# A change to a kernel

A Trainium2 kernel in Tile. Each change is traced through the code before it is run; then its result is given, and at the end why.

## The inputs

From the reference program:

~~~python
kernel_name = 'mk_gnn_resnorm_d1_gnn_r8_4d5555'
~~~

The reference program's inputs, by name, type and shape:

~~~text
x: float32 [12500, 128]
src: int32 [200000]
dst: int32 [200000]
edge_type_9: int32 [200000]
L0_gnn_W_msg: float32 [128, 128]
L0_gnn_b_msg: float32 [128]
L0_gnn_edge_embed: float32 [9, 128]
L0_gnn_W_ih: float32 [384, 128]
L0_gnn_W_hh: float32 [384, 128]
L0_gnn_b_ih: float32 [384]
L0_gnn_b_hh: float32 [384]
~~~

## The kernel

This version passes the check below. Lines that stand in the diff are not repeated here, as marked.

~~~python
import math
from contextlib import ExitStack
import numpy as np
import concourse.bass as bass
import concourse.tile as tile
from concourse import mybir
from concourse._compat import with_exitstack
F32 = mybir.dt.float32
F32R = mybir.dt.float32r
BF = mybir.dt.bfloat16
F16 = mybir.dt.float16
I32 = mybir.dt.int32
AF = mybir.ActivationFunctionType
OP = mybir.AluOpType
AX = mybir.AxisListType
PSUM = bass.MemoryType.PSUM
DRAM = bass.MemoryType.DRAM
N, E, H, NT = 12500, 200000, 128, 9
P = 128
NB = (N + P - 1) // P
CH = 256
NCHUNK = (N + CH - 1) // CH
ROWS = (E + P - 1) // P
FAR = 30000
# ... lines 25 to 83 stand in the diff
    c97 = [consts.tile([97, CH], F32R, name=f"c97_{i}") for i in range(2)]
# ... lines 85 to 90 stand in the diff
        wih = pool.tile([P, 3 * H], F32, name="wih")
        for a, b in ((0, 2), (1, 0), (2, 1)):
            S.dma_start(out=wih[:, a * H:(a + 1) * H], in_=W_ihT[:, b * H:(b + 1) * H])
        S.dma_start(out=whh, in_=W_hhT)
        bm = pool.tile([P, 1], F32, name="bm")
        S.dma_start(out=bm, in_=b_msgT)
        em = pool.tile([P, NT], F32, name="em")
        S.dma_start(out=em, in_=embT)
        bi = pool.tile([1, 2, 512], F32, name="bi")
        V.memset(bi, 0.0)
# ... lines 101 to 112 stand in the diff
        V.tensor_copy(r97, zero)
        V.tensor_copy(r97[:NT, :3 * H], pc[:NT, :3 * H])
        V.tensor_tensor(r97[32:32 + NT, :3 * H], pc[:NT, :3 * H], r97[:NT, :3 * H].bitcast(F32), op=OP.subtract)
        bs = pool.tile([1, 512], F32, name="bs")
        V.tensor_tensor(bs, bi[:, 0], bi[:, 1], op=OP.add)
        V.tensor_copy(r97[64:65], bs)
        V.tensor_tensor(r97[96:97], bs, r97[64:65].bitcast(F32), op=OP.subtract)
        V.memset(zero[64:65, :CH], 1.0)
# ... lines 121 to 154 stand in the diff
        nodes = min(CH, N - n0)
        nb = len(blocks)
# ... lines 157 to 299 stand in the diff
        with tc.tile_pool(name="gs", bufs=1) as gs, tc.tile_pool(name="gw", bufs=2) as gw, \
# ... lines 301 to 306 stand in the diff
            V.memset(ca[96:97], 1.0)
            with tc.For_i(0, ROWS) as i:
                ed = gw.tile([P, 3], I32, name="ed", tag="ed")
                S.dma_start(out=ed, in_=rec[bass.ds(i, 1)].rearrange("a e k -> (a e) k"))
                ef = gw.tile([P, 2], F32, name="ef", tag="ef")
                V.tensor_copy(ef[:, 0:1], ed[:, 0:1])
                V.tensor_scalar(ef[:, 1:2], ed[:, 2:3], 0.0, float(NT - 1), op0=OP.max, op1=OP.min)
                rows = gw.tile([P, H], F32, name="grow", tag="grow")
                G.indirect_dma_start(out=rows, out_offset=None, in_=x,
                                     in_offset=bass.IndirectOffsetOnAxis(ap=ed[:, 1:2], axis=0))
                eq = gw.tile([P, NT], F32, name="geq", tag="geq")
                V.tensor_scalar(eq, iota32[:, :NT], ef[:, 1:2], None, op0=OP.is_equal)
# ... lines 319 to 325 stand in the diff
                    p2 = gp.tile([P, 512], F32, name="p2", tag="p2")
                    T.matmul(p2[:NT, :w], eq, oh[:, :w], start=True, stop=True)
                    V.tensor_tensor(ca[:NT, k:k + w], ca[:NT, k:k + w], p2[:NT, :w], op=OP.add)
            V.tensor_copy(ca[32:32 + NT], ca[:NT])
# ... lines 330 to 336 stand in the diff
    nc = build(arrays)
    r = _run(nc, [arrays], core_ids=[0])
    return r.results[0]["out_0_dram"]
def lay_out(v):
    c = np.ascontiguousarray
    rec = np.zeros((EROWS * P, 3), np.int32)
    rec[:, 0] = FAR
    rec[:E, 0] = v["dst"]
    rec[:E, 1] = v["src"]
    rec[:E, 2] = v["edge_type_9"]
    dst = c(rec[:ROWS * P, 0])
    g = "L0_gnn_"
    return {f"in_{k}_dram": a for k, a in {
        "x": c(v["x"]),
        "xT": c(v["x"].T),
        "rec": rec.reshape(EROWS, P, 3),
        "dst_rows": dst.reshape(ROWS, P),
        "dst_first": c(dst[::P]),
        "slots": slot_table(),
        "W_msg": c(v[g + "W_msg"]),
        "b_msgT": c(v[g + "b_msg"].reshape(H, 1)),
        "embT": c(v[g + "edge_embed"].T),
        "W_ihT": c(v[g + "W_ih"].T),
        "W_hhT": c(v[g + "W_hh"].T),
        "b_ih": c(v[g + "b_ih"].reshape(1, 3 * H)),
        "b_hh": c(v[g + "b_hh"].reshape(1, 3 * H)),
    }.items()}
def build(arrays):
    import concourse.bacc as _bacc
    nc = _bacc.Bacc("TRN2", target_bir_lowering=False, num_devices=1)
    args = [nc.dram_tensor(k, a.shape, mybir.dt.from_np(a.dtype), kind="ExternalInput").ap() for k, a in arrays.items()]
    args.append(nc.dram_tensor("out_0_dram", (N, H), F32, kind="ExternalOutput").ap())
    with tile.TileContext(nc) as tc:
        body(tc, *args)
    return nc
~~~

## The check

Each version is built for the chip and then run in the instruction-level simulator with its race detector on. The run must end, and the outputs must be finite and agree with the reference within bounds. A version can fail by a data race, a semaphore race, a deadlock, NaN or inf, wrong values, a read of memory that it has not written, or a refusal by the build. The simulator fills memory that was never written with NaN and refuses most reads of bytes that still belong to an earlier tile. Tile gives a tile its slot at its first write; tiles of one tag take their slots in the order in which the code first writes them, while other ready work may be reordered; a deadlock over slots is found when the kernel is built. The race detector takes semaphore waits and drains, with what follows from them, as order. Queue order serves between TensorE's matmuls and transposes, except in the row-tile case below; on another engine it does not order a compute instruction's write after an earlier compute instruction's read, whatever the distance. It also counts as data races, when nothing orders them, two engines on one PSUM bank and 32-partition quadrant, reads included; two matmuls from different row tiles of one tiling mode into one bank and quadrant; and two Pool instructions in which different Q7 cores both read or both write the same 16 partitions, the cores being counted from each operand's start partition. A wait on an engine's compute instruction covers its earlier compute instructions. Most reads of SBUF or PSUM bytes last written under another tensor's name are refused, padding included.

## Change 1, to the kernel above

~~~diff
--- before.py
+++ after.py
@@ -25,59 +25,102 @@
 EPS = 1e-5
 Z = 5.0
 SEG = 20000
+DENSE = 3072
+COLS = 5
+DIRECT = 48
 def _mu(a, b):
     return E * (math.sqrt(b / N) - math.sqrt(a / N))
 def _up(m):
-    return m + Z * math.sqrt(m) + 4
+    return m + Z * math.sqrt(m) + Z * Z / 6
 def _dn(m):
-    return m - Z * math.sqrt(m) - 4
+    return m - Z * math.sqrt(m) - Z * Z / 6
+def _tiles(m):
+    return math.ceil(_up(m) / P)
 def plan_gather(n0):
+    last = n0
+    while _tiles(_mu(last, N)) > P or _mu(last, N) > SEG:
+        last += 1
+    t = _tiles(_mu(last, N))
+    back = []
+    for i in range(t):
+        hi = N - 1
+        while hi > last and _up(_mu(hi, N)) <= P * i:
+            hi -= 1
+        lo = last
+        while lo < hi and _dn(_mu(lo + 1, N)) >= P * (i + 1):
+            lo += 1
+        back.append((None, E - P * (i + 1), lo, hi - lo + 1))
+    back.reverse()
     slots, s = [], n0
-    while s < N:
+    parts = math.ceil(_mu(n0, last) / SEG) or 1
+    size = _mu(n0, last) / parts
+    while s < last:
         e = s + 1
-        while e < N and _mu(s, e + 1) <= SEG:
+        while e < last and _mu(s, e + 1) <= size * 1.02:
             e += 1
-        tiles = math.ceil(_up(_mu(s, e)) / P)
-        for i in range(tiles):
+        for i in range(_tiles(_mu(s, e))):
             lo = s
             while lo < e - 1 and _up(_mu(s, lo + 1)) <= P * i:
                 lo += 1
             hi = e - 1
             while hi > lo and _dn(_mu(s, hi)) >= P * (i + 1):
                 hi -= 1
-            slots.append((s, i, lo, hi - lo + 1))
+            slots.append((s, P * i, lo, hi - lo + 1))
         s = e
-    return slots
-SLOTS = plan_gather(0)
-NG = (len(SLOTS) + P - 1) // P
-WMAX = max(w for _, _, _, w in SLOTS)
-EROWS = ROWS + max(i for _, i, _, _ in SLOTS) + 2
+    return back, slots
+def plan_dense(n0, n1):
+    best = {n0: (0.0, None)}
+    for n in range(n0, n1):
+        for w in range(1, min(COLS, n1 - n) + 1):
+            t = _tiles(_mu(n, n + w))
+            if w > 1 and t > 2:
+                break
+            cost = best[n][0] + t * (330 + w * 66)
+            if n + w not in best or cost < best[n + w][0]:
+                best[n + w] = cost, (n, w, t)
+    windows, n = [], n1
+    while n > n0:
+        windows.append(best[n][1])
+        n = windows[-1][0]
+    return windows[::-1]
+def batches(windows):
+    out = []
+    for w in windows:
+        if not out or sum(x[1] for x in out[-1]) + w[1] > COLS:
+            out.append([])
+        out[-1].append(w)
+    return out
+BACK, FORW = plan_gather(DENSE)
+WIN = [plan_dense(b * P, (b + 1) * P) for b in range(DENSE // P)]
+DSLOT = [(n, P * i, n, w) for b in WIN for n, w, t in b for i in range(t)]
+assert max(t for b in WIN for _, _, t in b) * P <= 2048
+NGF = (len(FORW) + P - 1) // P
+NGD = (len(DSLOT) + P - 1) // P
+WMAX = max(s[3] for s in BACK + FORW)
+EROWS = ROWS + max(s[1] for s in FORW + DSLOT) // P + 2
 def slot_table():
-    t = np.zeros((P, 3, NG), np.float32)
-    for k, (s, i, lo, w) in enumerate(SLOTS):
-        t[k % P, :, k // P] = s, P * i, lo
+    t = np.zeros((P, 3, 1 + NGF + NGD), np.float32)
+    for g0, slots in ((0, BACK), (1, FORW), (1 + NGF, DSLOT)):
+        for k, (s, off, lo, w) in enumerate(slots):
+            t[k % P, :, g0 + k // P] = s or 0, off, lo
     return t
 @with_exitstack
 def body(ctx, tc, x, xT, rec, dst_rows, dst_first, slots, W_msg, b_msgT, embT, W_ihT, W_hhT, b_ih, b_hh, out):
     nc = tc.nc
     V, A, T, G, S = nc.vector, nc.scalar, nc.tensor, nc.gpsimd, nc.sync
+    rec_flat = rec.rearrange("r e k -> (r e k)")
     consts = ctx.enter_context(tc.tile_pool(name="consts", bufs=1))
     dram = ctx.enter_context(tc.tile_pool(name="dram", bufs=1, space=DRAM))
     table = dram.tile([N, 3 * H], BF, name="table")
-    iota_i = consts.tile([P, 512], I32, name="iota_i")
-    G.iota(iota_i, pattern=[[1, 512]], base=0, channel_multiplier=0)
-    part_i = consts.tile([P, P], I32, name="part_i")
-    G.iota(part_i, pattern=[[1, P]], base=0, channel_multiplier=-1)
-    iota16 = consts.tile([P, 512], F16, name="iota16")
-    V.tensor_copy(iota16, iota_i)
-    iota32 = consts.tile([P, 512], F32, name="iota32")
-    V.tensor_copy(iota32, iota_i)
+    iota16 = consts.tile([P, NB * COLS], F16, name="iota16")
+    G.iota(iota16, pattern=[[1, NB * COLS]], base=0, channel_multiplier=0, allow_small_or_imprecise_dtypes=True)
+    iota32 = consts.tile([P, P], F32, name="iota32")
+    G.iota(iota32, pattern=[[1, P]], base=0, channel_multiplier=0, allow_small_or_imprecise_dtypes=True)
     ident = consts.tile([P, P], F32, name="ident")
-    V.tensor_scalar(ident, part_i, 0.0, None, op0=OP.is_equal)
-    mhalf = consts.tile([P, 2], F32, name="mhalf")
-    V.memset(mhalf, -0.5)
-    zrow = consts.tile([1, 512], BF, name="zrow")
-    V.memset(zrow, 0.0)
+    G.iota(ident, pattern=[[1, P]], base=0, channel_multiplier=-1, allow_small_or_imprecise_dtypes=True)
+    V.tensor_scalar(ident, ident, 0.0, None, op0=OP.is_equal)
+    zeros = consts.tile([P, 512], BF, name="zeros")
+    V.memset(zeros, 0.0)
     wfold = consts.tile([P, 3 * H], F32, name="wfold")
     whh = consts.tile([P, 3 * H], F32, name="whh")
     r97 = consts.tile([97, 512], F32R, name="r97")
@@ -85,6 +128,7 @@
     csum = consts.tile([NT, NCHUNK], F32, name="csum")
     ones9 = consts.tile([NT, 1], F32, name="ones9")
     V.memset(ones9, 1.0)
+    flag = consts.tile([1, 1], I32, name="flag")
     def weights(pool, ps):
         wm = pool.tile([P, H], F32, name="wm")
         S.dma_start(out=wm, in_=W_msg)
@@ -101,12 +145,12 @@
         for a, b in ((0, 2), (1, 0), (2, 1)):
             S.dma_start(out=bi[:, 0, a * H:(a + 1) * H], in_=b_ih[:, b * H:(b + 1) * H])
         S.dma_start(out=bi[:, 1, H:], in_=b_hh)
-        pf = ps.tile([P, 512], F32, name="acc", tag="acc")
+        pf = ps.tile([P, 512], F32, name="g", tag="g")
         T.matmul(pf[:, :3 * H], wm, wih, start=True, stop=True)
         V.tensor_copy(wfold, pf[:, :3 * H])
         emb = pool.tile([P, NT], F32, name="emb")
         V.tensor_scalar(emb, em, bm, None, op0=OP.add)
-        pc = ps.tile([P, 512], F32, name="acc", tag="acc")
+        pc = ps.tile([P, 512], F32, name="g", tag="g")
         T.matmul(pc[:NT, :3 * H], emb, wih, start=True, stop=True)
         zero = pool.tile([97, 512], F32, name="zero")
         V.memset(zero, 0.0)
@@ -121,34 +165,24 @@
         V.memset(zero[96:97, :CH], 1.0)
         for c in c97:
             V.tensor_copy(c, zero[:, :CH])
-    def build_table(pool, tmp):
-        step = 14
-        for c in range(0, NB, step):
-            nb = min(step, NB - c)
-            full = min(nb, N // P - c)
-            rest = N - (c + full) * P if full < nb else 0
-            xc = tmp.tile([P, step, H], F32, name="xc", tag="xc")
-            xp = pool.tile([P, step, 3, H], BF, name="xp", tag="xp")
-            rr = tmp.tile([P, step, H], F32, name="rr", tag="rr")
-            def move(n, p, f, b0):
-                rows = slice((c + b0) * P, (c + b0) * P + n * p)
-                f(xc[:p, b0:b0 + n], x[rows].rearrange("(b p) f -> p b f", p=p))
-            def store(n, p, b0):
-                rows = slice((c + b0) * P, (c + b0) * P + n * p)
-                S.dma_start(out=table[rows].rearrange("(b p) f -> p b f", p=p),
-                            in_=xp[:p, b0:b0 + n].rearrange("p b k f -> p b (k f)"))
-            move(full, P, lambda o, i: S.dma_start(out=o, in_=i), 0)
-            if rest:
-                move(1, rest, lambda o, i: S.dma_start(out=o, in_=i), full)
-            for p, b0, b1 in ((P, 0, full), (rest, full, nb)):
-                if p and b1 > b0:
-                    A.activation(xp[:p, b0:b1, 0], xc[:p, b0:b1], AF.Copy)
-                    V.tensor_tensor(rr[:p, b0:b1], xc[:p, b0:b1], xp[:p, b0:b1, 0], op=OP.subtract)
-                    A.activation(xp[:p, b0:b1, 1], rr[:p, b0:b1], AF.Copy)
-                    V.tensor_tensor(xp[:p, b0:b1, 2], rr[:p, b0:b1], xp[:p, b0:b1, 1], op=OP.subtract)
-            store(full, P, 0)
-            if rest:
-                store(1, rest, full)
+    def split(xp, tmp):
+        step = 7
+        full = N // P
+        V.memset(xp[:, full:], 0.0)
+        for c in list(range(0, full, step)) + [full]:
+            nb = min(step, full - c) or 1
+            p = P if c < full else N - full * P
+            rows = slice(c * P, c * P + nb * p)
+            xc = tmp.tile([P, step, H], F32, name="xc", tag="xc")[:p, :nb]
+            rr = tmp.tile([P, step, H], F32, name="rr", tag="rr")[:p, :nb]
+            part = [xp[:p, c:c + nb, k * H:(k + 1) * H] for k in range(3)]
+            S.dma_start(out=xc, in_=x[rows].rearrange("(b p) f -> p b f", p=p))
+            A.activation(part[0], xc, AF.Copy)
+            V.tensor_tensor(rr, xc, part[0], op=OP.subtract)
+            A.activation(part[1], rr, AF.Copy)
+            V.tensor_tensor(part[2], rr, part[1], op=OP.subtract)
+            S.dma_start(out=table[rows].rearrange("(b p) f -> p b f", p=p), in_=xp[:p, c:c + nb])
+            yield
     def gru(st, cc, cr, k, work, ps, tag):
         n0 = k * CH
         blocks = [(b, min(P, N - n0 - b * P)) for b in range(CH // P) if n0 + b * P < N]
@@ -157,143 +191,329 @@
         xt = work.tile([P, CH], F32, name="xt", tag="xt")
         S.dma_start(out=xt[:, :nodes], in_=xT[:, n0:n0 + nodes])
         xn = work.tile([P, nb, H], F32, name="xn", tag="xn")
-        if nodes % P:
-            V.memset(xn[:, nb - 1], 0.0)
-        for b, p in blocks:
-            S.dma_start(out=xn[:p, b], in_=x[n0 + b * P:n0 + b * P + p])
         rz = work.tile([P, nb, 2 * H], F32, name="rz", tag="rz")
         t = work.tile([P, nb, H], F32, name="t", tag="t")
         if nodes % P:
-            V.memset(rz[:, nb - 1], 0.0)
-            V.memset(t[:, nb - 1], 0.0)
+            for y in (xn, rz, t):
+                V.memset(y[:, nb - 1], 0.0)
+        for b, p in blocks:
+            S.dma_start(out=xn[:p, b], in_=x[n0 + b * P:n0 + b * P + p])
         for b, p in blocks:
             g = ps.tile([P, 512], F32, name="g", tag=tag)
             c = slice(b * P, b * P + p)
             T.matmul(g[:p], cc[:, c], cr, start=True, stop=False)
             T.matmul(g[:p, H:], xt[:, c], whh, start=False, stop=False)
+            yield 870
             T.matmul(g[:p, :3 * H], st[:, c], wfold, start=False, stop=True)
             A.activation(rz[:p, b], g[:p, H:3 * H], AF.Sigmoid)
             V.tensor_tensor(t[:p, b], rz[:p, b, :H], g[:p, 3 * H:], op=OP.mult)
             V.tensor_tensor(t[:p, b], t[:p, b], g[:p, :H], op=OP.add)
-        n = work.tile([P, nb, H], F32, name="n", tag="n")
-        A.activation(n, t, AF.Tanh)
+            yield 650
+        A.activation(t, t, AF.Tanh)
         d = work.tile([P, nb, H], F32, name="d", tag="d")
-        V.tensor_tensor(d, xn, n, op=OP.subtract)
+        V.tensor_tensor(d, xn, t, op=OP.subtract)
         V.tensor_tensor(d, d, rz[:, :, H:], op=OP.mult)
-        V.tensor_tensor(n, n, xn, op=OP.add)
-        V.tensor_tensor(d, d, n, op=OP.add)
+        V.tensor_tensor(t, t, xn, op=OP.add)
+        V.tensor_tensor(d, d, t, op=OP.add)
         st6 = work.tile([P, nb, 6], F32, name="st6", tag="st6")
         mv = work.tile([P, nb, 2], F32, name="mv", tag="mv")
         for b, p in blocks:
             V.bn_stats(st6[:, b], d[:, b])
             V.bn_aggr(mv[:, b], st6[:, b])
-        rs = work.tile([P, nb, 1], F32, name="rs", tag="rs")
-        V.tensor_scalar(rs, mv[:, :, 1:2], EPS, None, op0=OP.add)
-        G.tensor_tensor(rs, rs, mhalf[:, :nb, None], op=OP.pow)
-        y = work.tile([P, nb, H], F32, name="y", tag="y")
+        v = work.tile([P, 3, nb], F32, name="v", tag="v")
+        V.tensor_scalar(v[:, 0], mv[:, :, 1], EPS, None, op0=OP.add)
+        V.tensor_scalar(v[:, 1].bitcast(I32), v[:, 0].bitcast(I32), -0.5, float(0x5F3759DF), op0=OP.mult, op1=OP.add)
+        for _ in range(4):
+            V.tensor_tensor(v[:, 2], v[:, 1], v[:, 1], op=OP.mult)
+            V.scalar_tensor_tensor(v[:, 2], v[:, 2], -0.5, v[:, 0], op0=OP.mult, op1=OP.mult)
+            V.scalar_tensor_tensor(v[:, 1], v[:, 2], 1.5, v[:, 1], op0=OP.add, op1=OP.mult)
         for b, p in blocks:
-            V.tensor_scalar(y[:p, b], d[:p, b], mv[:p, b, 0:1], rs[:p, b], op0=OP.subtract, op1=OP.mult)
-            S.dma_start(out=out[n0 + b * P:n0 + b * P + p], in_=y[:p, b])
+            V.tensor_scalar(d[:p, b], d[:p, b], mv[:p, b, 0:1], v[:p, 1, b:b + 1], op0=OP.subtract, op1=OP.mult)
+            S.dma_start(out=out[n0 + b * P:n0 + b * P + p], in_=d[:p, b])
+        yield 0
     with ExitStack() as fast:
         def pool(name, bufs, **kw):
             return fast.enter_context(tc.tile_pool(name=name, bufs=bufs, **kw))
-        acc = pool("acc", 3, space=PSUM)
-        gps = pool("gps", 2, space=PSUM)
-        tps = pool("tps", 2, space=PSUM)
-        prep = pool("prep", 1)
-        tmp = pool("tmp", 2)
-        gath = pool("gath", 16)
+        hps = pool("hps", 2, space=PSUM)
+        pps = pool("pps", 2, space=PSUM)
+        acc = pool("acc", 2, space=PSUM)
+        gps = pool("gps", 1, space=PSUM)
+        tps = pool("tps", 1, space=PSUM)
+        keep = pool("keep", 1)
+        prep = pool("prep", 2)
+        tmp = pool("tmp", 1)
+        gath = pool("gath", 12)
         oneh = pool("oneh", 4)
         work = pool("work", 2)
-        first = prep.tile([P, ROWS], I32, name="first")
-        S.dma_start(out=first, in_=bass.AP(tensor=dst_first.tensor, offset=dst_first.offset, ap=[[0, P], [1, ROWS]]))
-        tab = prep.tile([P, 3, NG], F32, name="tab")
-        S.dma_start(out=tab, in_=slots)
-        srcs, rels, typs = [], [], []
-        def prepare(g):
-            below = tmp.tile([P, ROWS], BF, name="below", tag="below")
-            cnt = tmp.tile([P, 4], F32, name="cnt", tag="cnt")
+        xp = keep.tile([P, NB, 3 * H], BF, name="xp")
+        tab = keep.tile([P, 3, 1 + NGF + NGD], F32, name="tab")
+        first = keep.tile([P, ROWS], I32, name="first")
+        def fetch(g):
+            raw = tmp.tile([P, 3 * P], I32, name="raw", tag="raw", bufs=2)
+            if g == 0:
+                n = len(BACK)
+                S.dma_start(out=raw[:n], in_=rec_flat[3 * (E - n * P):3 * E].rearrange("(s e) -> s e", s=n))
+                return raw, n
+            below = tmp.tile([P, ROWS], mybir.dt.uint8, name="below", tag="below")
+            cnt = tmp.tile([P, 4], F32, name="cnt", tag="cnt", bufs=2)
             bnd = tab[:, 0, g:g + 1]
             V.tensor_scalar(below, first, bnd, 0.0, op0=OP.is_lt, op1=OP.add, accum_out=cnt[:, 0:1])
             V.tensor_scalar(cnt[:, 1:2], cnt[:, 0:1], -1.0, 0.0, op0=OP.add, op1=OP.max)
-            ridx = tmp.tile([P, 2], I32, name="ridx", tag="ridx")
+            ridx = tmp.tile([P, 2], I32, name="ridx", tag="ridx", bufs=2)
             V.tensor_copy(ridx[:, 0:1], cnt[:, 1:2])
-            row = tmp.tile([P, P], I32, name="row", tag="row")
+            row = tmp.tile([P, P], I32, name="row", tag="row", bufs=2)
             G.indirect_dma_start(out=row, out_offset=None, in_=dst_rows,
                                  in_offset=bass.IndirectOffsetOnAxis(ap=ridx[:, 0:1], axis=0))
             V.tensor_scalar(below[:, :P], row, bnd, 0.0, op0=OP.is_lt, op1=OP.add, accum_out=cnt[:, 2:3])
             V.scalar_tensor_tensor(cnt[:, 3:4], cnt[:, 1:2], float(P), cnt[:, 2:3], op0=OP.mult, op1=OP.add)
             V.tensor_tensor(ridx[:, 1:2], cnt[:, 3:4], tab[:, 1, g:g + 1], op=OP.add)
-            raw = tmp.tile([P, 3 * P], I32, name="raw", tag="raw")
             G.indirect_dma_start(out=raw, out_offset=None, in_=rec,
                                  in_offset=bass.IndirectOffsetOnAxis(ap=ridx[:, 1:2], axis=1))
+            return raw, P
+        def types(ty, n):
+            eq = prep.tile([P, NT * P + P], BF, name="eq", tag="eq")
+            V.memset(eq[:, NT * n:], 0.0)
+            V.tensor_tensor(eq[:, :NT * n].rearrange("p (s t) -> p s t", t=NT),
+                            ty[:, :n, None].to_broadcast([P, n, NT]),
+                            iota32[:, None, :NT].to_broadcast([P, n, NT]), op=OP.is_equal)
+            return eq
+        def prepare_gather(g):
+            raw, n = fetch(g)
             r3 = raw.rearrange("p (e k) -> p k e", k=3)
-            pl = tmp.tile([P, 3, P], F32, name="pl", tag="pl")
-            V.tensor_scalar(pl[:, 0], r3[:, 0], tab[:, 2, g:g + 1], None, op0=OP.subtract)
-            A.activation(pl[:, 1], r3[:, 1], AF.Copy)
-            V.tensor_scalar(pl[:, 2], r3[:, 2], 0.0, float(NT - 1), op0=OP.max, op1=OP.min)
-            pt = tps.tile([P, 512], F32, name="pt", tag="pt")
-            for q in range(3):
-                T.transpose(pt[:, q * P:(q + 1) * P], pl[:, q], ident)
-            rel = prep.tile([P, P], F32, name=f"rel{g}")
-            A.activation(rel, pt[:, :P], AF.Copy)
-            src = prep.tile([P, P], I32, name=f"src{g}")
-            V.tensor_copy(src, pt[:, P:2 * P])
+            pl = tmp.tile([P, 4, P], F32, name="pl", tag="pl", bufs=2)
+            A.activation(pl[:n, 1], r3[:n, 1], AF.Copy)
+            V.tensor_scalar(pl[:n, 0], r3[:n, 0], tab[:n, 2, g:g + 1], None, op0=OP.subtract)
+            V.tensor_scalar(pl[:n, 2], r3[:n, 2], 0.0, float(NT - 1), op0=OP.max, op1=OP.min)
+            pt = tps.tile([P, 4, P], F32, name="pt", tag="pt")
+            for q in (1, 0, 2):
+                T.transpose(pt[:, q, :n], pl[:n, q], ident[:n, :n])
+            src = prep.tile([P, P], I32, name="src", tag="src")
+            V.tensor_copy(src[:, :n], pt[:, 1, :n])
+            rel = prep.tile([P, P], F32, name="rel", tag="rel")
+            A.activation(rel[:, :n], pt[:, 0, :n], AF.Copy)
             ty = tmp.tile([P, P], F32, name="ty", tag="ty")
-            A.activation(ty, pt[:, 2 * P:3 * P], AF.Copy)
-            eq = prep.tile([P, P, NT + 1], BF, name=f"eq{g}")
-            V.tensor_tensor(eq[:, :, :NT], ty[:, :, None].to_broadcast([P, P, NT]),
-                            iota32[:, None, :NT].to_broadcast([P, P, NT]), op=OP.is_equal)
-            srcs.append(src)
-            rels.append(rel)
-            typs.append(eq)
-        with tc.tile_pool(name="tab", bufs=2) as tp:
-            weights(tp, acc)
-            prepare(0)
-            build_table(tp, tp)
-            for g in range(1, NG):
-                prepare(g)
+            A.activation(ty[:, :n], pt[:, 2, :n], AF.Copy)
+            return src, rel, types(ty, n)
+        def prepare_dense(q):
+            g = 1 + NGF + q
+            n = min(P, len(DSLOT) - q * P)
+            raw, _ = fetch(g)
+            r3 = raw.rearrange("p (e k) -> p k e", k=3)
+            pl = tmp.tile([P, 4, P], F32, name="pl", tag="pl", bufs=2)
+            bits = tmp.tile([P, 2, P], I32, name="bits", tag="bits")
+            V.tensor_scalar(bits[:, 0], r3[:, 1], P - 1, None, op0=OP.bitwise_and)
+            V.tensor_scalar(bits[:, 1], r3[:, 1], 7, None, op0=OP.arith_shift_right)
+            A.activation(pl[:, 0], bits[:, 0], AF.Copy)
+            V.tensor_scalar(pl[:, 2], r3[:, 0], tab[:, 2, g:g + 1], None, op0=OP.subtract)
+            V.scalar_tensor_tensor(pl[:, 1], pl[:, 2], float(NB), bits[:, 1], op0=OP.mult, op1=OP.add)
+            V.tensor_scalar(pl[:, 3], r3[:, 2], 0.0, float(NT - 1), op0=OP.max, op1=OP.min)
+            pt = tps.tile([P, 4, P], F32, name="pt", tag="pt")
+            for k in range(4):
+                T.transpose(pt[:, k], pl[:, k], ident)
+            ed = prep.tile([P, 4, P], F32, name="ed", tag="ed")
+            A.activation(ed, pt, AF.Copy)
+            eqw = prep.tile([P, P, COLS], BF, name="eqw", tag="eqw")
+            V.tensor_tensor(eqw, ed[:, 2, :, None].to_broadcast([P, P, COLS]),
+                            iota32[:, None, :COLS].to_broadcast([P, P, COLS]), op=OP.is_equal)
+            return ed, eqw, types(ed[:, 3], n)
+        S.dma_start(out=tab, in_=slots)
+        S.dma_start(out=first, in_=bass.AP(tensor=dst_first.tensor, offset=dst_first.offset, ap=[[0, P], [1, ROWS]]))
         chunks, uses = {}, [0] * NCHUNK
-        for _, _, lo, w in SLOTS:
+        for _, _, lo, w in BACK + FORW:
             for k in range(lo // CH, (lo + w - 1) // CH + 1):
                 uses[k] += 1
+        queue = []
+        def counts(k, ps, at):
+            c = c97[k % 2]
+            V.tensor_scalar(c[:NT, at], ps, 0.0, 0.0, op0=OP.add, op1=OP.add, accum_out=csum[:, k:k + 1])
+            A.activation(c[32:32 + NT, at], ps, AF.Copy)
         def finish(k):
             ac = chunks.pop(k)
             st = work.tile([P, CH], F32, name="st", tag="st")
             A.activation(st, ac[:, :CH], AF.Copy)
-            c = c97[k % 2]
-            V.tensor_scalar(c[:NT], ac[:NT, CH:], 0.0, 0.0, op0=OP.add, op1=OP.add, accum_out=csum[:, k:k + 1])
-            A.activation(c[32:32 + NT], ac[:NT, CH:], AF.Copy)
-            gru(st, c, r97, k, work, gps, "g")
-        for s, (_, _, lo, w) in enumerate(SLOTS):
-            g, j = divmod(s, P)
+            counts(k, ac[:NT, CH:], slice(0, CH))
+            yield from gru(st, c97[k % 2], r97, k, work, gps, "g")
+        def gather(slot, ready, j, direct):
+            _, _, lo, w = slot
+            src, rel, eq = ready
             rows = gath.tile([P, 3 * H], BF, name="rows", tag="rows")
-            G.indirect_dma_start(out=rows, out_offset=None, in_=table,
-                                 in_offset=bass.IndirectOffsetOnAxis(ap=srcs[g][:, j:j + 1], axis=0))
+            idx = bass.IndirectOffsetOnAxis(ap=src[:, j:j + 1], axis=0)
             oh = oneh.tile([P, WMAX], BF, name="oh", tag="oh")
-            V.tensor_scalar(oh[:, :w], iota16[:, :w], rels[g][:, j:j + 1], None, op0=OP.is_equal)
+            if direct:
+                raw = rows[:, :2 * H].bitcast(F32)
+                G.indirect_dma_start(out=raw, out_offset=None, in_=x, in_offset=idx)
+                ohf = oneh.tile([P, WMAX], F32, name="ohf", tag="ohf", bufs=2)
+                V.tensor_scalar(ohf[:, :w], iota16[:, :w], rel[:, j:j + 1], None, op0=OP.is_equal)
+            else:
+                G.indirect_dma_start(out=rows, out_offset=None, in_=table, in_offset=idx)
+            V.tensor_scalar(oh[:, :w], iota16[:, :w], rel[:, j:j + 1], None, op0=OP.is_equal)
             for k in range(lo // CH, (lo + w - 1) // CH + 1):
                 if k not in chunks:
-                    ac = acc.tile([P, 512], F32, name="acc", tag="acc")
-                    chunks[k] = ac
-                    T.matmul(ac, zrow[:, :P], zrow, start=True, stop=False, skip_group_check=True)
+                    chunks[k] = acc.tile([P, 512], F32, name="acc", tag="acc")
+                    T.matmul(chunks[k], zeros[:, :P], zeros, start=True, stop=False, skip_group_check=True)
                 ac = chunks[k]
                 a, b = max(lo, k * CH), min(lo + w, (k + 1) * CH)
-                mv = oh[:, a - lo:b - lo]
                 uses[k] -= 1
-                for q in range(3):
-                    T.matmul(ac[:, a - k * CH:b - k * CH], rows[:, q * H:(q + 1) * H], mv,
+                if direct:
+                    T.matmul(ac[:, a - k * CH:b - k * CH], raw, ohf[:, a - lo:b - lo],
                              start=False, stop=False, skip_group_check=True)
-                T.matmul(ac[:NT, CH + a - k * CH:CH + b - k * CH], typs[g][:, j, :NT], mv,
+                else:
+                    for q in range(3):
+                        T.matmul(ac[:, a - k * CH:b - k * CH], rows[:, q * H:(q + 1) * H], oh[:, a - lo:b - lo],
+                                 start=False, stop=False, skip_group_check=True)
+                T.matmul(ac[:, CH + a - k * CH:CH + b - k * CH], eq[:, NT * j:NT * j + P], oh[:, a - lo:b - lo],
                          start=False, stop=uses[k] == 0, skip_group_check=True)
                 if uses[k] == 0:
-                    finish(k)
-        ct = work.tile([NT, 1], F32, name="ct", tag="ct")
-        V.tensor_reduce(ct, csum, AX.X, OP.add)
-        pt = tps.tile([P, 512], F32, name="pt", tag="pt")
-        T.matmul(pt[:1, :1], ct, ones9, start=True, stop=True)
-        flag = consts.tile([1, 1], I32, name="flag")
-        V.tensor_scalar(flag, pt[:1, :1], float(E), None, op0=OP.not_equal)
+                    queue.append(finish(k))
+            return w * 5 // 3 + 10
+        dready = {}
+        def dense_slot(s):
+            q, j = divmod(s, P)
+            if j == P // 2 or s == 0:
+                for z in (q, q + 1):
+                    if z < NGD and z not in dready:
+                        dready[z] = prepare_dense(z)
+            return dready[q], j
+        def histogram(b, am, pr, s):
+            for batch in batches(WIN[b]):
+                h = hps.tile([P, COLS * NB], F32, name="h", tag="h")
+                col = batch[0][0] - b * P
+                at = 0
+                for n, w, t in batch:
+                    for i in range(t):
+                        (ed, eqw, eq), j = dense_slot(s)
+                        s += 1
+                        o1 = oneh.tile([P, P], BF, name="o1", tag="o1")
+                        V.tensor_scalar(o1, iota16[:, :P], ed[:, 0, j:j + 1], None, op0=OP.is_equal)
+                        o2 = oneh.tile([P, COLS * NB], BF, name="o2", tag="o2")
+                        V.tensor_scalar(o2[:, :w * NB], iota16[:, :w * NB], ed[:, 1, j:j + 1], None, op0=OP.is_equal)
+                        T.matmul(h[:, at * NB:(at + w) * NB], o1, o2[:, :w * NB], start=i == 0, stop=i == t - 1,
+                                 skip_group_check=True)
+                        T.matmul(pr[:, 3 * H + n - b * P:3 * H + n - b * P + w], eq[:, NT * j:NT * j + P],
+                                 eqw[:, j, :w], start=i == 0, stop=i == t - 1, skip_group_check=True)
+                        yield w * 41 + 30
+                    at += w
+                A.activation(am[:, :, col:col + at].rearrange("p b n -> p n b"),
+                             h[:, :at * NB].rearrange("p (n b) -> p n b", b=NB), AF.Copy)
+        def product(b, am, pr, st):
+            for k in range(NB):
+                T.matmul(pr[:, :3 * H], am[:, k], xp[:, k], start=k == 0, stop=k == NB - 1, skip_group_check=True)
+                yield 163
+            s3 = work.tile([P, 3 * H], F32, name="s3", tag="s3", bufs=1)
+            A.activation(s3, pr[:, :3 * H], AF.Copy)
+            at = slice(b % 2 * P, b % 2 * P + P)
+            counts_at(b, pr[:NT, 3 * H:], at)
+            V.tensor_tensor(s3[:, H:2 * H], s3[:, H:2 * H], s3[:, 2 * H:], op=OP.add)
+            V.tensor_tensor(s3[:, :H], s3[:, :H], s3[:, H:2 * H], op=OP.add)
+            yield 0
+            pt = tps.tile([P, 4, P], F32, name="pt", tag="pt")
+            T.transpose(pt[:, 0], s3[:, :H], ident)
+            A.activation(st[:, at], pt[:, 0], AF.Copy)
+            yield 220
+        def counts_at(b, ps, at):
+            k = b // 2
+            c = cden[k % 2]
+            V.tensor_scalar(c[:NT, at], ps, 0.0, 0.0, op0=OP.add, op1=OP.add, accum_out=dsum[:, b:b + 1])
+            A.activation(c[32:32 + NT, at], ps, AF.Copy)
+        def dense(amp):
+            def sized(gen, n):
+                return gen, n
+            slot = 0
+            prev = None
+            for b in range(len(WIN) + 1):
+                steps = []
+                if b < len(WIN):
+                    am = amp.tile([P, NB, P], F16, name="am", tag="am")
+                    pr = pps.tile([P, 512], F32, name="pr", tag="pr")
+                    n = sum(t for _, _, t in WIN[b])
+                    steps.append((histogram(b, am, pr, slot), n))
+                    slot += n
+                if prev is not None:
+                    pb, pam, ppr = prev
+                    if pb % 2 == 0:
+                        st = work.tile([P, CH], F32, name="dst", tag="dst")
+                    steps.append((product(pb, pam, ppr, st), NB + 2))
+                done = [0] * len(steps)
+                live = set(range(len(steps)))
+                while live:
+                    i = min(live, key=lambda i: done[i] / steps[i][1])
+                    c = next(steps[i][0], None)
+                    done[i] += 1
+                    if c is None:
+                        live.discard(i)
+                    else:
+                        yield c
+                if prev is not None and pb % 2:
+                    queue.append(gru(st, cden[pb // 2 % 2], r97, pb // 2, work, gps, "g"))
+                prev = (b, am, pr) if b < len(WIN) else None
+        cden = [keep.tile([97, CH], F32R, name=f"cden{i}") for i in range(2)]
+        dsum = keep.tile([NT, len(WIN)], F32, name="dsum")
+        V.memset(csum, 0.0)
+        slots_all = [(s, 0, j) for j, s in enumerate(BACK)] + \
+                    [(s, 1 + j // P, j % P) for j, s in enumerate(FORW)]
+        ready = {0: prepare_gather(0)}
+        seen = 0
+        def one():
+            nonlocal seen
+            slot, g, j = slots_all[seen]
+            if g not in ready:
+                ready[g] = prepare_gather(g)
+            if j == P // 3 and g + 1 <= NGF and g + 1 not in ready:
+                ready[g + 1] = prepare_gather(g + 1)
+            seen += 1
+            return gather(slot, ready[g], j, seen <= DIRECT)
+        with tc.tile_pool(name="tab", bufs=2) as tp:
+            builder = split(xp, tp)
+            with tc.tile_pool(name="wts", bufs=1) as wp:
+                weights(wp, gps)
+            for c in cden:
+                V.tensor_copy(c, c97[0].bitcast(F32))
+            while seen < DIRECT:
+                next(builder, None)
+                for _ in range(3):
+                    one()
+                if queue:
+                    for _ in queue.pop(0):
+                        pass
+            for _ in builder:
+                pass
+        amp = pool("amp", 2)
+        stream = dense(amp)
+        total = sum(t * (w * 41 + 30) for b in WIN for _, w, t in b) + len(WIN) * NB * 163 + NCHUNK * 3100
+        left = len(slots_all) - seen
+        budget = 0.0
+        share = total / left
+        live = True
+        while seen < len(slots_all):
+            one()
+            budget += share
+            while budget > 0 and (queue or live):
+                if queue:
+                    c = next(queue[0], None)
+                    if c is None:
+                        queue.pop(0)
+                        continue
+                    budget -= c
+                    if not live:
+                        continue
+                c = next(stream, None)
+                if c is None:
+                    live = False
+                else:
+                    budget -= c
+        for c in stream:
+            if queue and next(queue[0], None) is None:
+                queue.pop(0)
+        while queue:
+            for _ in queue.pop(0):
+                pass
+        ct = keep.tile([NT, 2], F32, name="ct")
+        V.tensor_reduce(ct[:, 0:1], csum, AX.X, OP.add)
+        V.tensor_reduce(ct[:, 1:2], dsum, AX.X, OP.add)
+        V.tensor_tensor(ct[:, 0:1], ct[:, 0:1], ct[:, 1:2], op=OP.add)
+        pt = tps.tile([P, 4, P], F32, name="pt", tag="pt")
+        T.matmul(pt[:1, 0, :1], ct[:, 0:1], ones9, start=True, stop=True)
+        V.tensor_scalar(flag, pt[:1, 0, :1], float(E), None, op0=OP.not_equal)
     tc.strict_bb_all_engine_barrier()
     bad = nc.values_load(flag, min_val=0, max_val=1)
     with tc.If(bad != 0):
@@ -301,6 +521,8 @@
                 tc.tile_pool(name="gp", bufs=2, space=PSUM) as gp:
             sa = gs.tile([P, NCHUNK * CH], F32, name="sa")
             V.memset(sa, 0.0)
+            wide = gs.tile([P, 512], F32, name="wide")
+            G.iota(wide, pattern=[[1, 512]], base=0, channel_multiplier=0, allow_small_or_imprecise_dtypes=True)
             ca = gs.tile([97, NCHUNK * CH], F32, name="ca")
             V.memset(ca, 0.0)
             V.memset(ca[64:65], 1.0)
@@ -319,7 +541,7 @@
                 for k in range(0, NCHUNK * CH, 512):
                     w = min(512, NCHUNK * CH - k)
                     oh = gw.tile([P, 512], F32, name="goh", tag="goh")
-                    V.tensor_scalar(oh[:, :w], iota32[:, :w], float(k), ef[:, 0:1], op0=OP.add, op1=OP.is_equal)
+                    V.tensor_scalar(oh[:, :w], wide[:, :w], float(k), ef[:, 0:1], op0=OP.add, op1=OP.is_equal)
                     p1 = gp.tile([P, 512], F32, name="p1", tag="p1")
                     T.matmul(p1[:, :w], rows, oh[:, :w], start=True, stop=True)
                     V.tensor_tensor(sa[:, k:k + w], sa[:, k:k + w], p1[:, :w], op=OP.add)
@@ -330,7 +552,8 @@
             with tc.tile_pool(name="gg", bufs=1) as gg:
                 for k in range(NCHUNK):
                     cols = slice(k * CH, (k + 1) * CH)
-                    gru(sa[:, cols], ca[:, cols], r97.bitcast(F32), k, gg, gp, "g2")
+                    for _ in gru(sa[:, cols], ca[:, cols], r97.bitcast(F32), k, gg, gp, "g2"):
+                        pass
 def kernel(**inputs):
     from concourse.bass_utils import run_bass_kernel_spmd as _run
     arrays = lay_out({k: np.asarray(v) for k, v in inputs.items()})
~~~

### Trace

1. The hunks in order.
- Planning: `plan_gather` now returns `back, slots`; `plan_dense`, `batches`, `BACK`, `FORW`, `WIN`, `DSLOT` are new, and the slot table is wider.
- Constants: iota is written directly in F16 and F32; `zeros`, `flag` and `rec_flat` are new.
- `weights`: PSUM tag "acc" becomes "g" in `gps`.
- `build_table` becomes the generator `split`, which fills `xp` and stores `table`.
- `gru` becomes a generator, reuses `t` and `d`, and takes its inverse root by Newton steps on Vector.
- Pools: PSUM `hps` 2, `pps` 2, `acc` 2 (was 3), `gps` 1 (was 2), `tps` 1 (was 2); SBUF `keep`, `prep`, `tmp`, `gath` 12, `oneh` 4, later `amp` 2.
- `fetch`, `types`, `prepare_gather`, `prepare_dense`, `gather`, `histogram`, `product`, `dense` and the interleaving loops.
- Fallback: `wide` replaces `iota32`, and `gru` is drained.

2. Planning, dense part. `_mu(0, 1)` is 200000·sqrt(1/12500) = 1789. `_up` gives 1789 + 211.5 + 4.2 = 2004.7, so 16 tiles and 2048 edges; the assertion `<= 2048` holds with equality. DENSE is 24 blocks and 12 chunks of 256, so the dense and gathered parts share no chunk.

3. Planning, gathered part. `last` rises until `_tiles(_mu(last, N)) <= 128`. With r = sqrt(m), r² + 5r + 4.17 = 16384 gives r = 125.51 and m = 15752. Then sqrt(last/N) = 1 − 0.07876 = 0.92124, and last = 10608.5 rounded up, 10609. The SEG bound of 20000 does not bind. `BACK` has 128 slots starting at node 10609, and `FORW` covers 3072 to 10608. Node 10609 lies in chunk 41 (10496 to 10751), so both lists touch chunk 41.

4. Does every consumer see all its edges? `fetch(0)` reads the last n·128 edges straight from `rec_flat`, slot k on partition k, in the order of the reversed list. Earlier nodes' edges in slot 0 get negative `rel` and match nothing. The window trimming is consistent with the totals, and `flag` covers a miss. This closes.

5. SBUF space. In bytes per partition: `keep` 83936 (`xp` 98·384·2 = 75264, `first` 6252, `cden` 2048, the rest small); `consts` about 10496; `prep` 2·6912 = 13824; `tmp` about 11424; `gath` 12·768 = 9216; `oneh` about 7550 with WMAX near 160; `work` about 18176; `amp` 2·25088 = 50176. The sum is near 204800, against about 212992 usable by the Trainium skill's SBUF page. The "tab" pool closes before `amp` opens. It fits.

6. PSUM space. 2 + 2 + 2 + 1 + 1 = 8 banks. `h` is 490·4 = 1960 B and `pr` is 2048 B, one bank each. It fits with no bank to spare.

7. Accumulation bits. In `h` and in the last 128 columns of `pr`, each window's tiles run consecutively, and the next window's `start=i == 0` clears bits only after the previous window is complete. `product` starts columns 0:384 after the histogram of that block has ended. The Trainium skill's PSUM page says `first_mm` clears bits over the bank and leaves the data, so finished columns survive. `acc` is started once by the `zeros` matmul. This closes.

8. Operand reads. `eq[:, NT * j:NT * j + P]` at j = 127 ends at 1271, inside 1280, and `V.memset(eq[:, NT * n:], 0.0)` fills the tail. For `direct`, `rows[:, :2 * H].bitcast(F32)` is 128 floats, written by the gather under the same tile. `xp[:, full:]` is zeroed before the 84 remaining rows are written, so `product` at k = 97 reads no unwritten bytes. These close.

9. Slots of tag "acc". How many chunks are open together? `uses[k]` is counted over `BACK + FORW`, and a chunk's tile is freed only after `finish(k)`, queued when `uses[k] == 0`. `slots_all` runs all `BACK` first.

First trip: BACK[0] has lo = 10609, so it opens chunk 41 and takes one `acc` bank. The last `FORW` segment ends at e = 10609, and its last slot keeps hi = 10608, since `_dn` never reaches the end of that slot. So `uses[41]` stays above zero through all 128 BACK slots and until the end of FORW. Chunk 41 holds its bank throughout.

Next trips: windows crossing node 10752 open chunk 42, which takes the second bank.

10. Middle trip: the boundary 42/43 at node 11008. `_mu(11008, N)` = 200000·(1 − 0.93842) = about 12315 edges, near BACK index 128 − 96 = 32. The margin is 5·sqrt(12315) = 555 edges per side, about 69 nodes at 8 to 8.5 edges per node, plus 16 nodes for the slot itself: a window of roughly 150 nodes moving 16 nodes a slot. About nine consecutive slots therefore straddle the boundary. The first of them executes `chunks[k] = acc.tile(...)` for k = 43 while `uses[42]` is still positive by about eight slots and `uses[41]` is positive too. Three live tiles are wanted from `acc = pool("acc", 2, space=PSUM)`.

11. Could reordering free chunk 42 first? Its remaining matmuls come from later slots and do not write chunk 43's bank, so a scheduler might advance them. But each straddling slot also keeps its `oh` and `rows` until its own chunk 43 matmuls run, and these wait for the bank. `oneh` has 4 slots of `oh`, and these slots, near index 32, are below DIRECT = 48, so they also need `ohf` with `bufs=2`. After two straddling slots the third cannot write `ohf`, so the remaining six or so uses of chunk 42 cannot be issued. Chunk 42 cannot end without `ohf`, `ohf` cannot be freed without chunk 43's bank, and the bank cannot be freed without chunk 42 or 41. Chunk 41 needs FORW slots, which also come later through `oh`. The cycle closes.

12. Does shifting `last` by a node escape it? Any value from 10497 to 10751 leaves chunk 41 shared. Data do not enter, because the plan is computed from constants.

13. Remaining places, briefly. The inverse root uses float arithmetic on integer bits, an approximate seed with four Newton steps, which suffices. `gru` in `gps` with one bank serialises its blocks, and each `g` is read before the next is first written. The mixed F16 and BF matmul in `product` is not ruled on: the Trainium skill does not say. `wide` is written before the fallback loop reads it.

14. Weighing. The slot cycle follows from fixed planning numbers and pool sizes, on every schedule, and is met when Tile places slots at build. The mixed-dtype matmul is only an open question. The forecast is a deadlock over tag "acc" at the third open chunk, 43, with chunk 41 held by the split at node 10609.

Verdict before the run: it deadlocks (chance of passing: 5 in 100).

### Result

The version deadlocked.

~~~text
DeadlockException: Deadlock detected!
Tile acc_573 (needed by I-574, InstMatmult from kernel.py::353) is waiting for a slot of tag 'acc' (without tag= or offset=, a tile's tag is its name) of pool 'acc' (bufs=2); all of that tag's slots are held by acc_203, acc_321.
Tile eq_990 (needed by I-991, InstMemset from kernel.py::275) is waiting for a slot of tag 'eq' (without tag= or offset=, a tile's tag is its name) of pool 'prep' (bufs=2); all of that tag's slots are held by eq_137, eq_862.
Tile xt_2837 (needed by I-2838, InstDMACopy from kernel.py::192) is waiting for a slot of tag 'xt' (without tag= or offset=, a tile's tag is its name) of pool 'work' (bufs=2); all of that tag's slots are held by xt_1410, xt_733.
Tile xn_2839 (needed by I-2842, InstDMACopy from kernel.py::200) is waiting for a slot of tag 'xn' (without tag= or offset=, a tile's tag is its name) of pool 'work' (bufs=2); all of that tag's slots are held by xn_1412, xn_735.
Tile rows_793 (needed by I-797, InstDMACopy from kernel.py::344) is waiting for a slot of tag 'rows' (without tag= or offset=, a tile's tag is its name) of pool 'gath' (bufs=12); all of that tag's slots are held by rows_563, rows_577, rows_589, rows_609, rows_621, rows_633, rows_653, rows_665, rows_677, rows_697, rows_709, rows_719.
Tile ohf_594 (needed by I-595, InstTensorScalarPtr from kernel.py::346) is waiting for a slot of tag 'ohf' (without tag= or offset=, a tile's tag is its name) of pool 'oneh' (bufs=2); all of that tag's slots are held by ohf_568, ohf_582.
Tile oh_622 (needed by I-628, InstTensorScalarPtr from kernel.py::349) is waiting for a slot of tag 'oh' (without tag= or offset=, a tile's tag is its name) of pool 'oneh' (bufs=4); all of that tag's slots are held by oh_564, oh_578, oh_590, oh_610.
[cut]
~~~

## Trying a fix

Steps 9 to 11 found this: acc_203, acc_321 and acc_573 would be chunks 41, 42 and 43 on `bufs=2`. `last` must be a multiple of CH, so that the lists share no chunk. `eq` has the same slip: two gathered and two dense tiles share two slots.

~~~diff
--- before.py
+++ after.py
@@ -39,5 +39,5 @@
 def plan_gather(n0):
     last = n0
-    while _tiles(_mu(last, N)) > P or _mu(last, N) > SEG:
+    while _tiles(_mu(last, N)) > P or _mu(last, N) > SEG or last % CH:
         last += 1
     t = _tiles(_mu(last, N))
@@ -271,6 +271,6 @@
                                  in_offset=bass.IndirectOffsetOnAxis(ap=ridx[:, 1:2], axis=1))
             return raw, P
-        def types(ty, n):
-            eq = prep.tile([P, NT * P + P], BF, name="eq", tag="eq")
+        def types(ty, n, tag, bufs):
+            eq = prep.tile([P, NT * P + P], BF, name="eq", tag=tag, bufs=bufs)
             V.memset(eq[:, NT * n:], 0.0)
             V.tensor_tensor(eq[:, :NT * n].rearrange("p (s t) -> p s t", t=NT),
@@ -294,5 +294,5 @@
             ty = tmp.tile([P, P], F32, name="ty", tag="ty")
             A.activation(ty[:, :n], pt[:, 2, :n], AF.Copy)
-            return src, rel, types(ty, n)
+            return src, rel, types(ty, n, "eq", 2)
         def prepare_dense(q):
             g = 1 + NGF + q
@@ -316,5 +316,5 @@
             V.tensor_tensor(eqw, ed[:, 2, :, None].to_broadcast([P, P, COLS]),
                             iota32[:, None, :COLS].to_broadcast([P, P, COLS]), op=OP.is_equal)
-            return ed, eqw, types(ed[:, 3], n)
+            return ed, eqw, types(ed[:, 3], n, "eqd", 1)
         S.dma_start(out=tab, in_=slots)
         S.dma_start(out=first, in_=bass.AP(tensor=dst_first.tensor, offset=dst_first.offset, ap=[[0, P], [1, ROWS]]))
~~~

`last` becomes 10752, with 119 backward slots. Windows stay below 256 nodes, so a third chunk opens only after the first has had its last use, and two `acc` slots suffice. The dense `eqd` tile adds 2560 bytes per partition, near 207360 of about 212800. Its next tile waits only for dense matmuls that do not need it. The risk is a second cycle or a wrong value in the new dense path, which the build failure hid. Chance of passing: 72 in 100.

The patched version passed the check.

The run confirms that the split at 10752 and the separate dense tag together end the deadlock and keep the values right; it was made in the simulator, not on a chip. The patch cures the fault. The `eq` hunk was not tested alone, so its need is not proven. It gives up an overlap: `eqd` has one slot, so the next dense type table waits for the current one's last matmul. By the try's space total, two slots would fit as well.

## Why change 1 failed

The deciding rule is Tile's: a slot returns only after all accessors of its tile, and, as the check states, the first writes of one tag follow code order. Before the change one list ran in node order, so an accumulator's uses ended before its next but one opened, and `acc` had three slots. Each group's types also had a tile of its own, `name=f"eq{g}"`.

On a chip. The build stops while the instructions are being ordered, so no program exists and nothing reaches a chip.

The trace in hindsight. Steps 9 to 11 decided it, with the held accumulator and `ohf` blocking the escape. Step 10 is false in "about 69 nodes": `_mu` rises by 8.53 edges a node at 11008, and (555 + 4)/8.53 is about 66. Step 11's "six or so" is low too: the plan gives ten slots that straddle 11008 (BACK index 27 to 36), so after two of them eight uses of chunk 42 remain. The conclusion is unaffected. Step 1 calls `flag` new, but its tile only moved to an earlier place.

Step 8 checked the bytes of `eq` but not its shared tag, so the `eq` wait was missed. The `xt` and `xn` waits were not foreseen either, but they went away in the patched version with `gru` and the `work` pool untouched, so they needed no mending of their own. The mixed F16 and BF matmul left open in step 13 stands in the patched version, so the build and simulator accept it.

To carry over. When a gather plan is split into segments run in another order, check whether the split falls inside an accumulator chunk, and count the chunks open at once against the pool's `bufs`. Count also the users of each tag that two interleaved streams share.
